# A change to a kernel

A Trainium2 kernel in raw Bass. Each change is traced through the code before it is run; then its result is given, and at the end why.

## The inputs

From the reference program:

~~~python
kernel_name = 'mk_metaformer_d1_conv_nchw1024_r2_1088f7'
~~~

The reference program's inputs, by name, type and shape:

~~~text
x: float32 [4, 512, 24, 24]
L0_conv_global_token: float32 [1, 1, 128]
L0_conv_in_proj_w: float32 [512, 128]
L0_conv_conv_w: float32 [256, 4]
L0_conv_conv_b: float32 [256]
L0_conv_x_proj_w: float32 [40, 256]
L0_conv_dt_proj_w: float32 [256, 8]
L0_conv_dt_proj_b: float32 [256]
L0_conv_A_log: float32 [256, 16]
L0_conv_D: float32 [256]
L0_conv_out_proj_w: float32 [128, 256]
L0_ffn_gate_w: float32 [8, 512]
L0_ffn_w1: float32 [8, 512, 1024]
L0_ffn_w2: float32 [8, 1024, 512]
L0_ffn_w3: float32 [8, 512, 1024]
L0_ffn_sw1: float32 [1, 512, 1024]
L0_ffn_sw2: float32 [1, 1024, 512]
L0_ffn_sw3: float32 [1, 512, 1024]
~~~

## The kernel

This version passes the check below. Parts that the changes do not touch are left out, as marked.

~~~python
import concourse.bass as bass
from concourse import mybir
from contextlib import ExitStack
def kernel_body(nc, x, token, in_w, conv_w, conv_b, xp_w, dtp_w, dtp_b,
                                     A_log, D_skip, out_w, gate_w, w1, w2, w3, sw1, sw2, sw3, out):
    fp32, bf16, i32 = mybir.dt.float32, mybir.dt.bfloat16, mybir.dt.int32
    ALU, ACT, AX = mybir.AluOpType, mybir.ActivationFunctionType, mybir.AxisListType
    ds = bass.ds
    P = 128
    B, C, H, W = x.shape
    R = 2
    RR = R * R
    PIX = H * W
# ... lines 14 to 18 left out
    JC = 6
    HC = H // JC
    CP = HC * W
    T = CP * RR
    NCH = B * JC
    BC = 2 * NS
    E = gate_w.shape[0]
    I = w1.shape[2]
    IK = I // P
    TOK = B * PIX
# ... lines 29 to 43 left out
    xrows = nc.dram_tensor("xrows", (TOK + P, C), fp32, kind="Internal").ap()
# ... lines 45 to 48 left out
    with ctx:
        def sb(name, shape, dt=fp32):
            return ctx.enter_context(nc.sbuf_tensor(name, shape, dt))
        def sem(name):
            return ctx.enter_context(nc.semaphore(name))
        X = sb("X", [P, B * RR, PIX])
# ... lines 55 to 82 left out
        cen, sq, cen2, sq2 = (part(T).rearrange("p (r q) -> p r q", r=RR) for _ in range(4))
# ... lines 84 to 91 left out
        S = [sb(f"S{k}", [3 * BC, T], bf16) for k in range(2)]
        Rm = sb("Rm", [2 * BC, T])
        bcrow = sb("bcrow", [BC, T])
        dtr = sb("dtr", [RANK, T])
        absx = sb("absx", [P, HALF, T])
        relx = sb("relx", [P, HALF, T])
# ... lines 98 to 106 stand in the diff
        sel = sb("sel", [3 * BC, NS, P], bf16)
        Wu = sb("Wu", [P, HALF, TAPS, P])
        Wz = sb("Wz", [P, HALF, P])
        Wx = sb("Wx", [P, HALF, RK + RANK])
# ... lines 111 to 126 left out
        pair = [ctx.enter_context(nc.psum_tensor(f"pair{k}", [P, 2, 512], fp32)) for k in range(3)]
        single = [ctx.enter_context(nc.psum_tensor(f"single{k}", [P, 512], fp32)) for k in range(2)]
        bank = [pair[k // 2][:, k % 2, :] for k in range(6)] + [single[k][:, :] for k in range(2)]
        Yt, Dt = pair[0], pair[2]
        Bb = [bank[2], bank[3]]
        M0, M1 = bank[6], bank[7]
        STAT = T
# ... lines 134 to 138 left out
        s_zero, s_slots = sem("spare_rows_written"), sem("slots_preset")
        s_x0, s_x = sem("x_of_image_0_loaded"), sem("x_loaded")
        s_w = sem("expert_weights_loaded")
        s_w2 = sem("shared_w2_loaded")
# ... lines 143 to 148 stand in the diff
        f_hist = sem("f_hist_copied")
        f_ups, f_zps = sem("f_u_in_psum"), sem("f_z_in_psum")
        f_u, f_zc = sem("f_u_silu"), sem("f_z_copied")
        f_z = sem("f_z_silu")
# ... lines 153 to 161 left out
        m_B = sem("m_B_in_psum")
# ... lines 163 to 169 left out
        b_yd, b_ops, b_x = (sem("b_" + n) for n in "gated out_in_psum residual".split())
        b_mean, b_cen, b_sq, b_var, b_ln, b_rsq = (sem("b_" + n) for n in
                                                   "mean centred squared var ln rsqrt".split())
        b_st = sem("b_variance_copied")
        b_y2 = sem("b_rsqrt_squared")
        b_nw = sem("b_newton_step")
        b_xn = sem("b_normalised")
        b_tr, b_rows, b_lps, b_log = (sem("b_" + n) for n in
                                      "transposed rows_copied logits_in_psum logits".split())
        b_out = [sem("b_rows_stored0"), sem("b_rows_stored1")]
# ... lines 180 to 195 left out
        c_ld = [sem(f"c_sum_loaded{b}") for b in range(B)]
# ... lines 197 to 230 left out
        def after(eng, s, count):
            if not (isinstance(count, int) and count <= 0):
                eng.wait_ge(s, count)
        block = ctx.enter_context(nc.Block())
        def xchunk(b, j):
            return X[:, ds(b * RR, RR), j * CP:(j + 1) * CP] if not isinstance(b, int) else \
                X[:, b * RR:(b + 1) * RR, j * CP:(j + 1) * CP]
        def batches(eng, body):
# ... lines 239 to 241 left out
            body(B - 1, False, True)
        @block.sync
        def _(sp):
# ... lines 245 to 261 left out
            def load_x(b, done):
                sp.dma_start(X[:, b * RR:(b + 1) * RR, :].rearrange("p r q -> p (r q)"),
                             x[b].rearrange("(c r) h w -> c (r h w)", r=RR)).then_inc(done, 16)
            load_x(0, s_x0)
            with nc.allow_non_contiguous_dma(reason="a few vectors of 256 entries"):
                for dst, src in loads:
                    sp.dma_start(dst, src).then_inc(s_in, 16)
            for b in range(1, B):
                load_x(b, s_x)
            for dst, src in weights_of(0, WS0)[0:2]:
                sp.dma_start(dst, src).then_inc(s_w, 16)
            sp.wait_ge(s_const, NCONST)
            sp.dma_start(slots.rearrange("(p t) a -> p (t a)", p=P), tab[:, :, :].rearrange("p t a -> p (t a)")).then_inc(s_slots, 16)
            for rows_of in (xrows, yrows):
                sp.dma_start(rows_of[TOK:TOK + P, :], yd[:, :, :].rearrange("p h t -> p (h t)")[:, 0:C]).then_inc(s_zero, 16)
            def store_c(g, k):
                sp.wait_ge(f_cr, g + 1)
# ... lines 279 to 285 stand in the diff
                    g, k = b * JC + j, j % 2
                    for q in range(NS // CG):
                        G = j * (NS // CG) + q
                        if q == 0:
                            sp.wait_ge(f_cst, 16 * (g + 1))
                            sp.sem_inc(s_sp_passed, 1)
                        if not (first and G < 3):
                            sp.wait_ge(m_hC, NS * g + CG * (q - 2))
                        sp.dma_start(Cs[G % 3][:, :, :].rearrange("p c t -> p (c t)"),
                                     crows[k, q * CG:(q + 1) * CG, :].rearrange("c t -> (c t)").unsqueeze(0)
                                     .to_broadcast([P, CG * T])).then_inc(m_C[G % 3], 16)
                        if q == 1 and not (first and j < 3):
                            store_rows(g - 3, 1 - k)
                        if q == NS // CG - 2 and not (last and j == JC - 1):
# ... lines 300 to 302 left out
            for k in range(2):
                sp.wait_ge(b_out[k], 16 * (NCH // 2 - 2))
            sp.wait_ge(m_du, NCH)
            sp.wait_ge(f_dtu, NCH)
            def load_tile(t, k):
                sp.dma_start(xin[k], xrows[ds(t * P, P), :]).then_inc(t_x[k], 16)
            def store_tile(t, k):
                sp.wait_ge(t_y, t + 1)
                sp.dma_start(yrows[ds(t * P, P), :], yout[k]).then_inc(t_out[k], 16)
# ... lines 312 to 320 left out
            for k in range(2):
                sp.wait_ge(b_out[k], 16 * (NCH // 2))
# ... lines 323 to 325 left out
            for dst, src in weights_of(1, WS1):
                sp.dma_start(dst, src).then_inc(s_w, 16)
# ... lines 328 to 331 left out
            for q in range(2, E + 1):
# ... lines 333 to 338 left out
                for dst, src in weights_of(q, (WS0, WS1)[q % 2]):
                    sp.dma_start(dst, src).then_inc(s_w, 16)
# ... lines 341 to 344 left out
            for b in range(B):
                sp.dma_start(ysum[b], yrows[b * PIX:(b + 1) * PIX, :].rearrange("(j q) c -> q j c", j=JC)).then_inc(c_ld[b], 16)
            for b in range(B):
                for half in range(2):
                    sp.wait_ge(c_x, b * JC + (half + 1) * (JC // 2))
                    lo, hi = half * (H // 2), (half + 1) * (H // 2)
                    sp.dma_start(out[b:b + 1, :, lo:hi, :].rearrange("a (c r) h w -> c (a r) (h w)", r=RR),
                                 X[:, b * RR:(b + 1) * RR, lo * W:hi * W]).then_inc(c_out, 16)
            sp.wait_ge(c_out, 32 * B)
        @block.gpsimd
        def _(pool):
            pool.memset(ident[:, :], 0.0).then_inc(s_const, 1)
            pool.memset(meanw[:, :], 1.0 / C).then_inc(s_const, 1)
# ... lines 358 to 383 left out
            def on_a_count():
                pool.sem_inc(s_passed, 1)
            def softplus_tail(n, g, k):
                if n == 9:
# ... lines 388 to 391 left out
                    pool.tensor_tensor(dt[k][:, :, :], lnx[:, :, :], onex[:, :, :], ALU.subtract).then_inc(f_dt1, 1)
                if n == 10:
                    pool.wait_ge(f_dt1, 2 * g + 1)
                    pool.tensor_tensor(dt[k][:, :, :], dt[k][:, :, :], expx[:, :, :], ALU.add).then_inc(f_dt1, 1)
                if n == 11:
                    pool.wait_ge(f_dt1, 2 * g + 2)
                    pool.tensor_tensor(dt[k][:, :, :], dt[k][:, :, :], relx[:, :, :], ALU.add).then_inc(f_dt, 1)
# ... lines 399 to 402 left out
            def newton(g, stat, st_sem, y2_sem, nw_sem):
                pool.wait_ge(st_sem, g + 1)
                pool.wait_ge(y2_sem, g + 1)
                pool.tensor_tensor(stat[:, 3, :], stat[:, 3, :], stat[:, 0, :], ALU.mult).then_inc(nw_sem, 1)
                pool.wait_ge(nw_sem, 3 * g + 1)
                on_a_count()
                pool.tensor_scalar(stat[:, 3, :], stat[:, 3, :], -0.5, 1.5, ALU.mult, ALU.add).then_inc(nw_sem, 1)
                pool.wait_ge(nw_sem, 3 * g + 2)
                pool.tensor_tensor(stat[:, 3, :], stat[:, 3, :], stat[:, 2, :], ALU.mult).then_inc(nw_sem, 1)
            def history(g, k, start):
                after(pool, f_zps, 2 * (g - 1))
                if start:
                    on_a_count()
                    pool.tensor_copy(seq[k][:, 0:HIST], tokh[:, :]).then_inc(f_hist, 1)
                else:
                    pool.wait_ge(f_seq, g)
                    on_a_count()
                    pool.tensor_copy(seq[k][:, 0:HIST], seq[1 - k][:, T:T + HIST]).then_inc(f_hist, 1)
            def sequence(g, k):
                pool.wait_ge(f_nw, 3 * g + 3)
                after(pool, f_zps, 2 * (g - 1))
                pool.wait_ge(f_cen, g + 1)
                sview = seq[k][:, HIST:].rearrange("p (h a w e) -> p a e h w", h=HC, a=R, w=W)
                cview = cen.rearrange("p (a e) (h w) -> p a e h w", a=R, h=HC)
                rview = st[:, 3, :].rearrange("p (h w) -> p h w", h=HC).unsqueeze(1).to_broadcast([P, R, HC, W])
                for a in range(R):
                    done = pool.tensor_tensor(sview[:, a], cview[:, a], rview, ALU.mult)
                done.then_inc(f_seq, 1)
            def low_part(g, k):
                pool.wait_ge(f_mid, g + 1)
                pool.tensor_tensor(S[k][0:BC, :], Rm[0:BC, :], S[k][0:BC, :], ALU.subtract).then_inc(f_lo, 1)
            def normalise(g):
# ... lines 435 to 440 stand in the diff
            sequence(0, 0)
            history(1, 1, False)
# ... lines 443 to 448 stand in the diff
                for j in range(JC):
# ... lines 450 to 455 stand in the diff
                        pool.wait_ge(m_h, i + 1)
                        G = (NS * j + n) // CG
                        if n % CG == 0:
                            pool.wait_ge(m_C[G % 3], 16 * (b * (NS * JC // CG // 3) + G // 3 + 1))
                        after(pool, m_y, i - RING + 1)
                        pool.tensor_tensor(hC[m], hs[:, (NS * j + n) % HRING, :, :],
                                           Cs[G % 3][:, n % CG, :].unsqueeze(1).to_broadcast([P, HALF, T]),
                                           ALU.mult).then_inc(m_hC, 1)
                        if front1 and n == 4:
                            newton(g + 2, st, f_st, f_y2, f_nw)
                        if front1 and n == 5:
# ... lines 467 to 487 stand in the diff
                for s in range(2):
                    pool.indirect_dma_start(
                        out=slots, out_offset=bass.IndirectOffsetOnAxis(ap=dsti[:, s, g:g + 1], axis=0),
# ... lines 491 to 497 left out
            pool.wait_ge(b_out[0], 16 * (NCH // 2))
            pool.wait_ge(b_out[1], 16 * (NCH // 2))
            def gather(t, k):
                pool.wait_ge(t_xps, t - 1)
                on_a_count()
                pool.tensor_copy(gix[:, k:k + 1], tabi[:, ds(t - SHT, 1)]).then_inc(r_gix, 1)
                pool.wait_ge(r_gix, t - SHT + 1)
                on_a_count()
                pool.indirect_dma_start(out=xin[k], out_offset=None, in_=xrows,
                                        in_offset=bass.IndirectOffsetOnAxis(ap=gix[:, k:k + 1], axis=0)).then_inc(t_g[k], 16)
            def add_rows(t, k):
                after(pool, t_add[1 - k], (t - SHT + k) * 8)
                on_a_count()
                pool.tensor_copy(aix[:, k:k + 1], tabi[:, ds(t - SHT, 1)]).then_inc(r_aix, 1)
                pool.wait_ge(t_y, t + 1)
                pool.wait_ge(r_aix, t - SHT + 1)
                on_a_count()
                pool.indirect_dma_start(out=yrows, out_offset=bass.IndirectOffsetOnAxis(ap=aix[:, k:k + 1], axis=0),
                                        in_=yout[k], in_offset=None, compute_op=ALU.add).then_inc(t_add[k], 16)
# ... lines 517 to 532 left out
        def _(sc):
            nsc = nc.scalar
            sc.wait_ge(s_in, 16 * 14)
            nsc.activation(An[:, :, :], al_raw, ACT.Exp).then_inc(s_setup, 1)
# ... lines 537 to 546 left out
            def z_copy(g, r, h):
# ... lines 548 to 550 left out
                nsc.activation(z[r][:, h, :], M1[:, 0:T], ACT.Copy).then_inc(f_zc, 1)
            def silu_z(g, r):
                sc.wait_ge(f_zc, 2 * g + 2)
                nsc.activation(z[r][:, :, :], z[r][:, :, :], ACT.Silu).then_inc(f_z, 1)
            def bc_hi(g, k):
                sc.wait_ge(f_bcps, g + 1)
                after(sc, m_B, NS * (g - 1))
                nsc.activation(S[k][:, :], M0[0:3 * BC, 0:T], ACT.Copy).then_inc(f_hi, 1)
                after(sc, f_cst, 16 * g)
                nsc.activation(bcrow[:, :], M0[0:BC, 0:T], ACT.Copy).then_inc(f_cr, 1)
                after(sc, f_dtps, 2 * g)
                nsc.activation(dtr[:, :], M0[RK:RK + RANK, 0:T], ACT.Copy).then_inc(f_rank, 1)
            def bc_mid(g, k):
                sc.wait_ge(f_res, g + 1)
                nsc.activation(S[k][0:2 * BC, :], Rm[:, :], ACT.Copy).then_inc(f_mid, 1)
            def abs_relu(g):
                after(sc, f_dt, g)
                for h in range(HALF):
                    sc.wait_ge(f_dtps, 2 * g + h + 1)
                    nsc.activation(absx[:, h, :], (M0, M1)[h][:, 0:T], ACT.Abs, bias=db[:, h:h + 1])
                    nsc.activation(relx[:, h, :], (M0, M1)[h][:, 0:T], ACT.Relu, bias=db[:, h:h + 1])\
                       .then_inc(f_abs, 1)
            def exps(g):
                sc.wait_ge(f_abs, 2 * g + 2)
                nsc.activation(expx[:, :, :], absx[:, :, :], ACT.Exp, scale=-1.0).then_inc(f_exp, 1)
                sc.wait_ge(f_exp, g + 1)
                nsc.activation(onex[:, :, :], expx[:, :, :], ACT.Identity, bias=1.0).then_inc(f_one, 1)
                nsc.preload_act_table_set("natural_log")
                nsc.activation(lnx[:, :, :], expx[:, :, :], ACT.Ln, bias=1.0).then_inc(f_ln1, 1)
                sc.wait_ge(f_one, g + 1)
                nsc.activation(onex[:, :, :], onex[:, :, :], ACT.Copy, bias=-1.0).then_inc(f_e1, 1)
                exp_and_ln()
            def square(g, cen_done, sq_done, src, dst, var_done):
                sc.wait_ge(cen_done, g + 1)
                after(sc, var_done, g)
                nsc.activation(dst, src, ACT.Square).then_inc(sq_done, 1)
            def rsqrt(g, stat, st_sem, ln_sem, rsq_sem, y2_sem, free, count):
                sc.wait_ge(st_sem, g + 1)
                nsc.activation(stat[:, 1, :], stat[:, 0, :], ACT.Ln).then_inc(ln_sem, 1)
                sc.wait_ge(ln_sem, g + 1)
                after(sc, free, count)
                nsc.activation(stat[:, 2, :], stat[:, 1, :], ACT.Exp, scale=-0.5).then_inc(rsq_sem, 1)
                sc.wait_ge(rsq_sem, g + 1)
                nsc.activation(stat[:, 3, :], stat[:, 2, :], ACT.Square).then_inc(y2_sem, 1)
            def front_rsqrt(g):
# ... lines 596 to 605 stand in the diff
                nsc.activation(dst, ps[0:CP, 0:E], ACT.Copy).then_inc(b_log, 1)
            def carry_pair(g, j, q):
                i = NS * g + 2 * q
                s = (NS * j + 2 * q) % HRING
                sc.wait_ge(m_h, i + 2)
                nsc.activation(carry[:, 2 * q:2 * q + 2, :], hs[:, s:s + 2, :, T - 1], ACT.Copy).then_inc(m_carry, 1)
            sc.wait_ge(s_setup, SETUP + 1)
            for h in range(HALF):
                nsc.activation(u[1][:, h, 0:1], M0[:, h:h + 1], ACT.Silu, bias=cb[:, h:h + 1])\
                   .then_inc(s_setup, 1)
            sc.wait_ge(s_setup, SETUP + 4)
            nsc.activation(S[1][:, 0:1], M0[0:3 * BC, 4:5], ACT.Copy)
            nsc.activation(dtr[:, 0:1], M0[RK:RK + RANK, 4:5], ACT.Copy).then_inc(s_setup, 1)
            sc.wait_ge(s_setup, SETUP + 6)
            nsc.activation(S[1][0:2 * BC, 0:1], Rm[:, 0:1], ACT.Copy).then_inc(s_setup, 1)
            sc.wait_ge(s_setup, SETUP + 9)
            for h in range(HALF):
                nsc.activation(absx[:, h, 0:1], M0[:, 12 + h:13 + h], ACT.Abs, bias=db[:, h:h + 1])
                nsc.activation(relx[:, h, 0:1], M0[:, 12 + h:13 + h], ACT.Relu, bias=db[:, h:h + 1])\
                   .then_inc(s_setup, 1)
            sc.wait_ge(s_setup, SETUP + 11)
            nsc.activation(expx[:, :, 0:1], absx[:, :, 0:1], ACT.Exp, scale=-1.0).then_inc(s_setup, 1)
            sc.wait_ge(s_setup, SETUP + 12)
            nsc.activation(onex[:, :, 0:1], expx[:, :, 0:1], ACT.Identity, bias=1.0)
            nsc.activation(lnx[:, :, 0:1], expx[:, :, 0:1], ACT.Ln, bias=1.0).then_inc(s_setup, 1)
            sc.wait_ge(s_setup, TOKEN_DONE)
            exp_and_ln()
            for g in range(2):
                square(g, f_cen, f_sq, cen, sq, f_var)
                front_rsqrt(g)
            silu_u(0, 0)
            exp_and_ln()
            bc_hi(0, 0)
            z_copy(0, 0, 0)
# ... lines 640 to 647 stand in the diff
                    front = not (last and j == JC - 1)
# ... lines 649 to 654 stand in the diff
                            sc.wait_ge(f_dt, g + 1)
                        after(sc, m_h, i - AHEAD + 1)
                        for h in range(HALF):
                            a = nsc.activation(dA[(NS * j + n) % AHEAD][:, h, :], dt[k][:, h, :], ACT.Exp,
                                               scale=An[:, h, n:n + 1])
                        a.then_inc(m_dA, 1)
                        if n % 2 == 0:
                            if n >= HRING:
# ... lines 663 to 669 stand in the diff
                                silu_u(g + 1, 1 - k)
                            silu_z(g, j % 3)
                            exp_and_ln()
                        if front1 and n == 7:
                            front_rsqrt(g + 2)
# ... lines 675 to 681 stand in the diff
                            z_copy(g + 1, (j + 1) % 3, 1)
                        if front and n == 12:
# ... lines 684 to 701 stand in the diff
                if isinstance(t, int) and t == 0:
                    sc.wait_ge(b_yd, NCH)
                nsc.activation(xT[k].rearrange("p r t -> p (r t)"), bank[4][:, :], ACT.Copy).then_inc(t_xT, 1)
            def silu(t, q):
                sc.wait_ge(t_h, 2 * t + q + 1)
                if not (isinstance(t, int) and t == 0):
                    sc.wait_ge(t_act, 2 * t + q - 1)
                nsc.activation(sil[q], bank[q][:, :], ACT.Silu).then_inc(t_silu, 1)
            def y_copy(t, k, routed=False):
                sc.wait_ge(t_yps, t + 1)
                if isinstance(t, int) and t in (SHT, SHT + 1):
                    sc.wait_ge(t_out[k], 16 * (SHT // 2))
                elif not (isinstance(t, int) and t < 2):
# ... lines 715 to 718 left out
                nsc.activation(yout[k], bank[7][:, :], ACT.Copy).then_inc(t_y, 1)
            def tile(t, k, behind, ahead, routed=False):
# ... lines 721 to 724 left out
                if behind:
# ... lines 726 to 736 left out
            logits(NCH - 1, M1)
# ... lines 738 to 740 left out
            nsc.activation(rt[1], rt[0], ACT.Exp).then_inc(r_exp, 1)
# ... lines 742 to 754 left out
        def _(v):
# ... lines 756 to 776 left out
            nv.tensor_tensor(Rm[:, 0:1], M0[0:2 * BC, 4:5], S[1][0:2 * BC, 0:1], ALU.subtract).then_inc(s_setup, 1)
            v.wait_ge(s_setup, SETUP + 7)
            nv.tensor_tensor(S[1][0:BC, 0:1], Rm[0:BC, 0:1], S[1][0:BC, 0:1], ALU.subtract).then_inc(s_setup, 1)
            v.wait_ge(s_setup, SETUP + 13)
            nv.scalar_tensor_tensor(out=onex[:, :, 0], in0=onex[:, :, 0], scalar=-1.0, in1=expx[:, :, 0],
                                    op0=ALU.add, op1=ALU.subtract).then_inc(s_setup, 1)
            v.wait_ge(s_setup, SETUP + 14)
            nv.tensor_tensor(lnx[:, :, 0], lnx[:, :, 0], onex[:, :, 0], ALU.subtract).then_inc(s_setup, 1)
            v.wait_ge(s_setup, SETUP + 15)
            nv.tensor_tensor(lnx[:, :, 0], lnx[:, :, 0], relx[:, :, 0], ALU.add).then_inc(s_setup, 1)
# ... lines 787 to 789 left out
            for h in range(HALF):
                last = nv.tensor_scalar(h0[:, :, h], M0[:, 16:16 + NS], lnx[:, h, 0:1], None, ALU.mult)
            last.then_inc(s_setup, 1)
            def variance(g, stat, var_sem, st_sem, nw_sem, ps, eps):
                v.wait_ge(var_sem, g + 1)
                after(v, nw_sem, 3 * g)
                nv.tensor_scalar(stat[:, 0, :], ps, eps, None, ALU.add).then_inc(st_sem, 1)
            def front_variance(g, ps):
                variance(g, st, f_var, f_st, f_nw, ps, EPS_C)
            def back_variance(g, ps):
                variance(g, st2, b_var, b_st, b_nw, ps, EPS_T)
            def centre(g, b, j, mean_sem, done, dst, ps, free, count):
                v.wait_ge(mean_sem, g + 1)
                after(v, free, count)
                nv.tensor_tensor(dst, xchunk(b, j), ps.unsqueeze(1).to_broadcast([P, RR, CP]),
                                 ALU.subtract).then_inc(done, 1)
            def residue(g, k):
# ... lines 807 to 809 left out
                after(v, f_mid, g)
                after(v, f_lo, g)
                nv.tensor_tensor(Rm[:, :], M0[0:2 * BC, 0:T], S[k][0:2 * BC, :], ALU.subtract).then_inc(f_res, 1)
            def gate_y(g, r):
                v.wait_ge(m_y, NS * (g + 1))
# ... lines 815 to 835 stand in the diff
                    g, k = b * JC + j, j % 2
                    front = not (last and j == JC - 1)
                    front1 = not (last and j >= JC - 2)
                    front0 = not (last and j >= JC - 3)
                    late = not (first and j < 2)
                    behind = not (first and j == 0)
                    bb, bj = (b if j else b - 1), (j - 1) % JC
                    for n in range(NS):
                        i = NS * g + n
                        m = (NS * j + n) % HRING
                        stat = Bb[n % 2][:, STAT:STAT + CP]
# ... lines 847 to 858 stand in the diff
                        nv.tensor_tensor(Dt[:, :, 0:T], dtu[k][:, :, :],
                                         Bb[n % 2][:, 0:T].unsqueeze(1).to_broadcast([P, HALF, T]),
                                         ALU.mult).then_inc(m_dBu, 1)
                        if behind and n == 3:
# ... lines 863 to 870 stand in the diff
                        after(v, m_carry, NPAIR * g + (n - HRING) // 2 + 1)
                        for h in range(HALF):
                            init = (h0 if j == 0 else carry)[:, n, h:h + 1]
                            scan = nv.tensor_tensor_scan(hs[:, m, h, :], dA[(NS * j + n) % AHEAD][:, h, :],
                                                         Dt[:, h, 0:T], init, ALU.mult, ALU.add)
                        scan.then_inc(m_h, 1)
# ... lines 877 to 884 stand in the diff
                ins.then_inc(r_ch, 1)
                v.wait_ge(r_ch, step[0])
            Lv = Lg[:, :, :]
# ... lines 888 to 891 left out
            def wide(t):
                return t.unsqueeze(2).to_broadcast([CP, NCH, E])
# ... lines 894 to 897 left out
            def softmax_and_greater():
# ... lines 899 to 901 left out
                link(nv.reduce_max(mx, Lv, AX.X))
                link(nv.tensor_tensor(g3(q0), Lv, wide(mx), ALU.subtract))
                v.wait_ge(r_exp, 1)
                link(nv.reduce_sum(mx, g3(q1), AX.X))
                link(nv.reciprocal(mx, mx))
                link(nv.tensor_tensor(g3(q1), g3(q1), wide(mx), ALU.mult))
                for e in range(E):
                    s_e = g3(q1)[:, :, e:e + 1].to_broadcast([CP, NCH, E])
                    link(nv.tensor_tensor(c4[:, :, e, :], g3(q1), s_e, ALU.is_gt))
                link(nv.reduce_sum(g3(q2), c4, AX.X))
            def choose():
                for e in range(E):
                    s_e = g3(q1)[:, :, e:e + 1].to_broadcast([CP, NCH, E])
                    link(nv.tensor_tensor(c4[:, :, e, :], g3(q1), s_e, ALU.is_equal))
                    link(nv.tensor_tensor(c4[:, :, e, :], c4[:, :, e, :],
                                          low[:, e, :].unsqueeze(1).to_broadcast([CP, NCH, E]), ALU.mult))
                link(nv.reduce_sum(g3(q3), c4, AX.X))
                link(nv.tensor_tensor(q2, q2, q3, ALU.add))
# ... lines 920 to 964 left out
            def tables():
# ... lines 966 to 973 left out
                link(nv.tensor_scalar(twait[:, :], tset[:, :], 48.0, 32.0, ALU.mult, ALU.add))
# ... lines 975 to 977 left out
            def gate(t, q, routed):
# ... lines 979 to 984 left out
                else:
                    nv.tensor_tensor(act[q], sil[q], bank[2 + q][:, :], ALU.mult).then_inc(t_act, 1)
            def actT_copy(t, q):
# ... lines 988 to 990 left out
                nv.tensor_copy(actT[q].rearrange("p k t -> p (k t)"), bank[5 + q][:, :]).then_inc(t_aT, 1)
# ... lines 992 to 1016 left out
            for g in range(NCH):
                b, j = g // JC, g % JC
                v.wait_ge(c_ps, g + 1)
                xv = xchunk(b, j)
                nv.tensor_tensor(xv, xv, bank[g % 8][:, 0:T].rearrange("p (r q) -> p r q", r=RR), ALU.add).then_inc(c_x, 1)
        @block.tensor
        def _(pe):
# ... lines 1024 to 1036 left out
            for r in range(RR):
                last = te.transpose(bank[3][:, 256 + r * E:256 + (r + 1) * E], gw_raw[:, r::RR], ident[0:E, 0:E])
            last.then_inc(s_setup, 1)
            pe.wait_ge(s_setup, SETUP)
            for h in range(HALF):
                last = mm(M0[:, h:h + 1], Wu[:, h, TAPS - 1, :], tokh[:, HIST - 1:HIST], start=True, stop=True)
            last.then_inc(s_setup, 1)
            pe.wait_ge(s_setup, SETUP + 3)
            for h in range(HALF):
                last = mm(M0[0:RK + RANK, 4:5], Wx[:, h, :], u[1][:, h, 0:1], start=(h == 0), stop=(h == HALF - 1))
            last.then_inc(s_setup, 1)
            pe.wait_ge(s_setup, SETUP + 8)
            for h in range(HALF):
                last = mm(M0[:, 12 + h:13 + h], Wd[:, h, :], dtr[:, 0:1], start=True, stop=True)
            last.then_inc(s_setup, 1)
            pe.wait_ge(s_setup, SETUP + 17)
            for n in range(NS):
                last = mm(M0[:, 16 + n:17 + n], sel[:, n, :], S[1][:, 0:1], start=True, stop=True)
            last.then_inc(s_setup, 1)
            def mean_of(x4, done, ps):
                for r in range(RR):
                    last = mm(ps, meanw[:, :], x4[:, r, :], start=(r == 0), stop=(r == RR - 1))
                last.then_inc(done, 1)
            def u_taps(g, k, h, two, done):
                for tap in (2 * two, 2 * two + 1):
                    last = mm((M0, M1)[h][:, 0:T], Wu[:, h, tap, :], seq[k][:, tap:tap + T],
                              start=(tap == 0), stop=(tap == TAPS - 1))
                if done:
                    last.then_inc(f_ups, 1)
            def u_second(g, k, two):
                if two == 0:
                    pe.wait_ge(f_seq, g + 1)
                    pe.wait_ge(f_hist, g + 1)
                    after(pe, f_abs, 2 * g)
                    after(pe, b_rows, g - 3)
                u_taps(g, k, 1, two, two == 1)
            def u_first(g, k, two):
# ... lines 1074 to 1080 stand in the diff
            def projections(g, k):
                pe.wait_ge(f_u, 2 * g + 2)
                for h in range(HALF):
                    last = mm(M0[0:RK + RANK, 0:T], Wx[:, h, :], u[k][:, h, :], start=(h == 0), stop=(h == HALF - 1))
# ... lines 1085 to 1089 left out
            def dt_product(g):
                pe.wait_ge(f_hi, g + 1)
                pe.wait_ge(f_cr, g + 1)
                pe.wait_ge(f_rank, g + 1)
                pe.wait_ge(f_res, g + 1)
                mm(M0[:, 0:T], Wd[:, 0, :], dtr[:, :], start=True, stop=True).then_inc(f_dtps, 1)
                pe.wait_ge(f_zc, 2 * g + 2)
# ... lines 1097 to 1103 stand in the diff
                last.then_inc(b_ops, 1)
            def row_transposes(g):
                pe.wait_ge(b_xn, g + 1)
                after(pe, b_rows, g)
                for r in range(RR):
                    last = te.transpose(M1[0:CP, r * P:(r + 1) * P], cen2[:, r, :], ident[:, :])
                last.then_inc(b_tr, 1)
            def gate_logits(g, ps):
                for r in range(RR):
                    last = mm(ps[0:CP, 0:E], cen2[:, r, :], gT[:, r, :], start=(r == 0), stop=(r == RR - 1))
                last.then_inc(b_lps, 1)
            pe.wait_ge(s_setup, TOKEN_DONE)
            pe.wait_ge(s_x0, 16)
            for g in range(2):
                mean_of(xchunk(0, g), f_mean, bank[g][:, 0:CP])
            mean_of(xchunk(0, 2), f_mean, bank[4][:, 0:CP])
            for g in range(2):
                pe.wait_ge(f_sq, g + 1)
                mean_of(sq, f_var, bank[2 + g][:, 0:CP])
# ... lines 1123 to 1132 left out
            pe.wait_ge(f_st, 2)
            pe.wait_ge(s_x, 16 * (B - 1))
            def spread(g, j, n):
                mm(Bb[n % 2][:, 0:T], sel[:, n, :], S[j % 2][:, :], start=True, stop=True).then_inc(m_B, 1)
            def add_y(g, n):
                pe.wait_ge(m_hC, NS * g + n + 1)
                if n == 0:
                    after(pe, b_yd, g)
# ... lines 1141 to 1150 left out
            def batch(b, first, last):
                for j in range(JC):
                    g, k = b * JC + j, j % 2
                    front = not (last and j == JC - 1)
                    front1 = not (last and j >= JC - 2)
                    front0 = not (last and j >= JC - 3)
                    late = not (first and j < 2)
                    behind = not (first and j == 0)
                    bb, bj = (b if j else b - 1), (j - 1) % JC
                    for n in range(NS):
                        stat = Bb[n % 2][:, STAT:STAT + CP]
# ... lines 1162 to 1170 stand in the diff
                        if front0 and n == 8:
# ... lines 1172 to 1180 stand in the diff
                        elif front:
                            if n == NS - 2:
                                pe.wait_ge(f_lo, g + 2)
                            spread(g + 1, j + 1, n + 2 - NS)
                        if n < 3:
                            if behind:
# ... lines 1187 to 1193 left out
                        if front and n < 2:
                            u_first(g + 1, 1 - k, n)
                        if front and n == 3:
                            projections(g + 1, 1 - k)
                        if front and n == 5:
                            z_second(g + 1, 1 - k)
                        if front and n == 7:
                            dt_product(g + 1)
# ... lines 1202 to 1211 stand in the diff
            batches(pe, batch)
            for n in range(NS - 3, NS):
                add_y(NCH - 1, n)
            pe.wait_ge(b_rows, NCH - 2)
            pe.wait_ge(b_sq, NCH - 1)
            mean_of(sq2, b_var, M1[:, 0:CP])
            out_product(NCH - 1)
            pe.wait_ge(b_st, NCH - 1)
            row_transposes(NCH - 2)
            pe.wait_ge(b_rows, NCH - 1)
            gate_logits(NCH - 2, M1)
            pe.wait_ge(b_log, NCH - 1)
            pe.wait_ge(b_x, NCH)
            mean_of(xchunk(B - 1, JC - 1), b_mean, M1[:, 0:CP])
            def counts():
                pe.wait_ge(r_ch, R_CHOSEN)
                mm(bank[5][0:CP, 0:NCH * E], tri[:, :], rt[3], start=True, stop=True)
                mm(bank[6][0:CP, 0:NCH * E], one96[:, :], rt[3], start=True, stop=True).then_inc(r_ps, 1)
            def x_transpose(t, k, routed=False):
# ... lines 1231 to 1234 left out
                if not (isinstance(t, int) and t == 0):
                    pe.wait_ge(t_xT, t)
                for r in range(RR):
                    last = te.transpose(bank[4][:, r * P:(r + 1) * P], xin[k][:, r * P:(r + 1) * P], ident[:, :])
                last.then_inc(t_xps, 1)
            def set_of(t, routed):
                return pe.value_load(toff[0:1, ds(t, 1)], min_val=0, max_val=SETW) if routed else 0
            def up(t, k, routed):
                off = set_of(t, routed)
                if routed:
                    loaded = pe.value_load(twait[0:1, ds(t, 1)], min_val=32, max_val=32 + 48 * E)
                    pe.wait_ge(s_w, loaded)
                pe.wait_ge(t_xT, t + 1)
                for q in range(2):
                    if not (isinstance(t, int) and t == 0):
# ... lines 1250 to 1297 left out
            pe.wait_ge(b_rows, NCH)
# ... lines 1299 to 1348 left out
~~~

## The check

Each version is built for the chip and then run in the instruction-level simulator with its race detector on. The run must end, and the outputs must be finite and agree with the reference within bounds. A version can fail by a data race, a semaphore race, a deadlock, NaN or inf, wrong values, a read of memory that it has not written, or a refusal by the build. The simulator fills memory that was never written with NaN and refuses most reads of bytes that still belong to an earlier tile.

## Change 1, to the kernel above

~~~diff
--- before.py
+++ after.py
@@ -98,9 +98,12 @@
         expx = sb("expx", [P, HALF, T])
         lnx = absx
         onex = sb("onex", [P, HALF, T])
+        mcp = sb("mcp", [P, CP])
+        mcp2 = sb("mcp2", [P, CP])
+        ocp = sb("ocp", [P, T])
         st = sb("st", [P, 4, CP])
         st2 = sb("st2", [P, 4, CP])
-        rows = [sb(f"rows{k}", [CP, C]) for k in range(2)]
+        rows = sb("rows", [CP, C])
         carry = sb("carry", [P, NS, HALF])
         h0 = sb("h0", [P, NS, HALF])
         tokh = sb("tokh", [P, HIST])
@@ -143,6 +146,7 @@
         f_mean, f_cen, f_sq, f_var, f_ln, f_rsq = (sem("f_" + n) for n in
                                                    "mean centred squared var ln rsqrt".split())
         f_st = sem("f_variance_copied")
+        f_mc, b_mc, b_oc = sem("f_mean_copied"), sem("b_mean_copied"), sem("b_out_copied")
         f_y2 = sem("f_rsqrt_squared")
         f_nw = sem("f_newton_step")
         f_seq = sem("f_seq_written")
@@ -279,7 +283,7 @@
                 sp.dma_start(crows[k], bcrow[NS:BC, :]).then_inc(f_cst, 16)
             def store_rows(g, k):
                 sp.wait_ge(b_rows, g + 1)
-                sp.dma_start(xrows[ds(g * CP, CP), :], rows[k][:, :]).then_inc(b_out[k], 16)
+                sp.dma_start(xrows[ds(g * CP, CP), :], rows[:, :]).then_inc(b_out[k], 16)
             store_c(0, 0)
             def batch(b, first, last):
                 for j in range(JC):
@@ -435,6 +439,22 @@
                 pool.wait_ge(b_nw, 3 * g + 3)
                 pool.tensor_tensor(cen2, cen2, st2[:, 3, :].unsqueeze(1).to_broadcast([P, RR, CP]),
                                    ALU.mult).then_inc(b_xn, 1)
+            def centre(b, j, mean, mc_sem, copied, done, dst, free, count):
+                pool.wait_ge(mc_sem, copied)
+                after(pool, free, count)
+                pool.tensor_tensor(dst, xchunk(b, j), mean[:, :].unsqueeze(1).to_broadcast([P, RR, CP]),
+                                   ALU.subtract).then_inc(done, 1)
+            def front_centre(g, b, j):
+                centre(b, j, mcp, f_mc, g - 1, f_cen, cen, f_seq, g)
+            def back_centre(g, b, j):
+                centre(b, j, mcp2, b_mc, g + 1, b_cen, cen2, b_lps, g)
+            def residual(g, b, j):
+                pool.wait_ge(b_oc, g + 1)
+                ov = ocp[:, :].rearrange("p (h a w e) -> p a e h w", h=HC, a=R, w=W)
+                for a in range(R):
+                    xv = X[:, ds(b * RR + a * R, R), j * CP:(j + 1) * CP].rearrange("p e (h w) -> p e h w", h=HC)
+                    done = pool.tensor_tensor(xv, xv, ov[:, a], ALU.add)
+                done.then_inc(b_x, 1)
             pool.wait_ge(s_in, 16 * 14)
             history(0, 0, True)
             newton(0, st, f_st, f_y2, f_nw)
@@ -443,6 +463,7 @@
             newton(1, st, f_st, f_y2, f_nw)
             sequence(1, 1)
             low_part(0, 0)
+            front_centre(2, 0, 2)
             for n in range(NS):
                 softplus_tail(n, 0, 0)
             def batch(b, first, last):
@@ -450,6 +471,9 @@
                     g, k = b * JC + j, j % 2
                     front = not (last and j == JC - 1)
                     front1 = not (last and j >= JC - 2)
+                    front0 = not (last and j >= JC - 3)
+                    behind = not (first and j == 0)
+                    bb, bj = (b if j else b - 1), (j - 1) % JC
                     for n in range(NS):
                         i = NS * g + n
                         m = n % RING
@@ -467,21 +491,30 @@
                             history(g + 2, k, j == JC - 2)
                             sequence(g + 2, k)
                         if not (first and j < 2):
-                            if n == 6:
+                            if n == 7:
                                 newton(g - 2, st2, b_st, b_y2, b_nw)
-                            if n == 7:
+                            if n == 8:
                                 normalise(g - 2)
-                        if front and n == 8:
+                        if front and n == 6:
                             low_part(g + 1, 1 - k)
                         if front:
                             softplus_tail(n, g + 1, 1 - k)
+                        if behind and n == 11:
+                            residual(g - 1, bb, bj)
+                        if front0 and n == 13:
+                            front_centre(g + 3, b if j < JC - 3 else b + 1, (j + 3) % JC)
+                        if behind and n == 14:
+                            back_centre(g - 1, bb, bj)
             batches(pool, batch)
             pool.wait_ge(m_h, NS * NCH)
             dst, src = weights_of(0, WS0)[2]
             pool.dma_start(dst, src).then_inc(s_w2, 16)
-            for g in (NCH - 2, NCH - 1):
-                newton(g, st2, b_st, b_y2, b_nw)
-                normalise(g)
+            newton(NCH - 2, st2, b_st, b_y2, b_nw)
+            normalise(NCH - 2)
+            residual(NCH - 1, B - 1, JC - 1)
+            back_centre(NCH - 1, B - 1, JC - 1)
+            newton(NCH - 1, st2, b_st, b_y2, b_nw)
+            normalise(NCH - 1)
             pool.wait_ge(r_place, 1)
             pool.wait_ge(s_slots, 16)
             for g in range(NCH):
@@ -596,10 +629,18 @@
                 rsqrt(g, st, f_st, f_ln, f_rsq, f_y2, f_seq, g)
             def back_rsqrt(g):
                 rsqrt(g, st2, b_st, b_ln, b_rsq, b_y2, b_xn, g)
+            def mean_copy(g, dst, ps, mean_sem, mc_sem, cen_sem):
+                sc.wait_ge(mean_sem, g + 1)
+                after(sc, cen_sem, g)
+                nsc.activation(dst[:, :], ps, ACT.Copy).then_inc(mc_sem, 1)
+            def out_copy(g):
+                sc.wait_ge(b_ops, g + 1)
+                after(sc, b_x, g)
+                nsc.activation(ocp[:, :], M0[:, 0:T], ACT.Copy).then_inc(b_oc, 1)
             def rows_copy(g, k):
                 sc.wait_ge(b_tr, g + 1)
-                after(sc, b_out[k], ((g - k) // 2) * 16 if isinstance(g, int) else (g - k) * 8)
-                nsc.activation(rows[k][:, :], M1[0:CP, :], ACT.Copy).then_inc(b_rows, 1)
+                after(sc, b_out[1 - k], (g + k) * 8)
+                nsc.activation(rows[:, :], M1[0:CP, :], ACT.Copy).then_inc(b_rows, 1)
             def logits(g, ps):
                 sc.wait_ge(b_lps, g + 1)
                 dst = Lg[:, g, :] if isinstance(g, int) else Lg[:, ds(g, 1), :].rearrange("p a e -> p (a e)")
@@ -640,8 +681,8 @@
             bc_mid(0, 0)
             z_copy(0, 0, 1)
             abs_relu(0)
+            mean_copy(2, mcp, bank[4][:, 0:CP], f_mean, f_mc, f_cen)
             exps(0)
-            square(2, f_cen, f_sq, cen, sq, f_var)
             def batch(b, first, last):
                 for j in range(JC):
                     g, k = b * JC + j, j % 2
@@ -649,6 +690,8 @@
                     front1 = not (last and j >= JC - 2)
                     front0 = not (last and j >= JC - 3)
                     late = not (first and j < 2)
+                    behind = not (first and j == 0)
+                    behind2 = not (first and j < 2)
                     for n in range(NS):
                         i = NS * g + n
                         if n == 0:
@@ -663,7 +706,11 @@
                                 carry_pair(g, j, (n - HRING) // 2)
                             elif not (first and j == 0):
                                 carry_pair(g - 1, (j - 1) % JC, (n + NS - HRING) // 2)
-                        if late and n == 3:
+                        if front1 and n == 1:
+                            square(g + 2, f_cen, f_sq, cen, sq, f_var)
+                        if behind2 and n == 2:
+                            mean_copy(g - 2, mcp2, Bb[1][:, STAT:STAT + CP], b_mean, b_mc, b_cen)
+                        if late and n == 5:
                             square(g - 2, b_cen, b_sq, cen2, sq2, b_var)
                         if n == 6:
                             if front:
@@ -675,7 +722,7 @@
                         if front and n == 8:
                             bc_hi(g + 1, 1 - k)
                             z_copy(g + 1, (j + 1) % 3, 0)
-                        if late and n == 9:
+                        if late and n == 11:
                             back_rsqrt(g - 2)
                         if front and n == 10:
                             bc_mid(g + 1, 1 - k)
@@ -684,18 +731,21 @@
                             abs_relu(g + 1)
                         if front and n == 13:
                             exps(g + 1)
-                        if late and n == 14:
+                        if front0 and n == 13:
+                            mean_copy(g + 3, mcp, Bb[0][:, STAT:STAT + CP], f_mean, f_mc, f_cen)
+                        if behind and n == 14:
+                            out_copy(g - 1)
+                        if late and n == 15:
                             rows_copy(g - 2, k)
-                        if n == 15:
-                            if front0:
-                                square(g + 3, f_cen, f_sq, cen, sq, f_var)
-                            if late:
-                                logits(g - 2, M0)
+                            logits(g - 2, M0)
             batches(sc, batch)
+            mean_copy(NCH - 2, mcp2, Bb[1][:, STAT:STAT + CP], b_mean, b_mc, b_cen)
             square(NCH - 2, b_cen, b_sq, cen2, sq2, b_var)
             back_rsqrt(NCH - 2)
+            out_copy(NCH - 1)
             rows_copy(NCH - 2, 0)
             logits(NCH - 2, M1)
+            mean_copy(NCH - 1, mcp2, M1[:, 0:CP], b_mean, b_mc, b_cen)
             square(NCH - 1, b_cen, b_sq, cen2, sq2, b_var)
             def xT_copy(t, k):
                 sc.wait_ge(t_xps, t + 1)
@@ -815,21 +865,12 @@
                 v.wait_ge(f_z, g + 1)
                 after(v, b_ops, g)
                 nv.tensor_tensor(yd[:, :, :], Yt[:, :, 0:T], z[r][:, :, :], ALU.mult).then_inc(b_yd, 1)
-            def residual(g, b, j):
-                v.wait_ge(b_ops, g + 1)
-                ov = M0[:, 0:T].rearrange("p (h a w e) -> p a e h w", h=HC, a=R, w=W)
-                for a in range(R):
-                    xv = X[:, ds(b * RR + a * R, R), j * CP:(j + 1) * CP].rearrange("p e (h w) -> p e h w", h=HC)
-                    done = nv.tensor_tensor(xv, xv, ov[:, a], ALU.add)
-                done.then_inc(b_x, 1)
             v.wait_ge(s_setup, TOKEN_DONE)
             v.wait_ge(s_x0, 16)
             for g in range(2):
                 centre(g, 0, g, f_mean, f_cen, cen, bank[g][:, 0:CP], f_seq, g)
                 front_variance(g, bank[2 + g][:, 0:CP])
             residue(0, 0)
-            centre(2, 0, 2, f_mean, f_cen, cen, bank[4][:, 0:CP], f_seq, 2)
-            v.wait_ge(f_cen, 3)
             v.wait_ge(s_x, 16 * (B - 1))
             def batch(b, first, last):
                 for j in range(JC):
@@ -847,12 +888,8 @@
                         v.wait_ge(m_B, i + 1)
                         if front1 and n == 2:
                             front_variance(g + 2, stat)
-                        if late and n == 4:
+                        if late and n == 6:
                             back_variance(g - 2, stat)
-                        if front0 and n == 10:
-                            centre(g + 3, b if j < JC - 3 else b + 1, (j + 3) % JC, f_mean, f_cen, cen, stat, f_seq, g + 3)
-                        if behind and n == 14:
-                            centre(g - 1, bb, bj, b_mean, b_cen, cen2, stat, b_lps, g - 1)
                         if n == 0:
                             v.wait_ge(f_dtu, g + 1)
                         after(v, m_h, i)
@@ -863,8 +900,6 @@
                             gate_y(g - 1, (j - 1) % 3)
                         if front and n == 5:
                             residue(g + 1, 1 - k)
-                        if behind and n == 11:
-                            residual(g - 1, bb, bj)
                         v.wait_ge(m_dBu, i + 1)
                         v.wait_ge(m_dA, i + 1)
                         after(v, m_hC, i - HRING + 1)
@@ -877,8 +912,6 @@
             batches(v, batch)
             back_variance(NCH - 2, M1[:, 0:CP])
             gate_y(NCH - 1, (NCH - 1) % 3)
-            residual(NCH - 1, B - 1, JC - 1)
-            centre(NCH - 1, B - 1, JC - 1, b_mean, b_cen, cen2, M1[:, 0:CP], b_lps, NCH - 1)
             step = [0]
             def link(ins):
                 step[0] += 1
@@ -1074,7 +1107,7 @@
                 if two == 0:
                     after(pe, f_abs, 2 * g)
                     after(pe, b_log, g - 3)
-                    after(pe, b_x, g - 2)
+                    after(pe, b_oc, g - 2)
                 u_taps(g, k, 0, two, two == 1)
             def z_product(g, k, h):
                 mm(M1[:, 0:T], Wz[:, h, :], seq[k][:, HIST:HIST + T], start=True, stop=True).then_inc(f_zps, 1)
@@ -1097,7 +1130,7 @@
                 mm(M1[:, 0:T], Wd[:, 1, :], dtr[:, :], start=True, stop=True).then_inc(f_dtps, 1)
             def out_product(g):
                 pe.wait_ge(b_yd, g + 1)
-                after(pe, b_x, g)
+                after(pe, b_oc, g)
                 after(pe, b_log, g - 1)
                 for h in range(HALF):
                     last = mm(M0[:, 0:T], Wo[:, h, :], yd[:, h, :], start=(h == 0), stop=(h == HALF - 1))
@@ -1162,9 +1195,9 @@
                         pe.wait_ge(m_dBu, NS * g + n + 1)
                         if front1 and n == 0:
                             pe.wait_ge(f_sq, g + 3)
-                            after(pe, b_cen, g - 1)
+                            pe.wait_ge(f_mc, g + 1)
                             mean_of(sq, f_var, stat)
-                        if late and n == 2:
+                        if late and n == 4:
                             pe.wait_ge(b_sq, g - 1)
                             pe.wait_ge(f_st, g + 3 if front1 else NCH)
                             mean_of(sq2, b_var, stat)
@@ -1172,9 +1205,9 @@
                             after(pe, b_st, g - 1)
                             pe.wait_ge(f_st, g + 3)
                             mean_of(xchunk(b if j < JC - 3 else b + 1, (j + 3) % JC), f_mean, stat)
-                        if behind and n == 12:
+                        if behind and n == 13:
                             pe.wait_ge(b_x, g)
-                            pe.wait_ge(f_cen, g + 4 if front0 else NCH)
+                            after(pe, b_mc, g - 1)
                             mean_of(xchunk(bb, bj), b_mean, stat)
                         if n < NS - 2:
                             spread(g, j, n + 2)
@@ -1202,10 +1235,11 @@
                         if behind and n == 9:
                             after(pe, f_abs, 2 * g + 4 if front else 2 * NCH)
                             out_product(g - 1)
-                        if late and n == 10:
+                        if late and n == 11:
                             after(pe, f_abs, 2 * g + 4 if front else 2 * NCH)
                             row_transposes(g - 2)
                         if late and n == 12:
+                            pe.wait_ge(b_oc, g)
                             gate_logits(g - 2, M0)
                         if front1 and n >= 14:
                             u_second(g + 2, k, n - 14)
~~~

### Trace

1. Hunks in order.
- Buffers: `mcp`, `mcp2`, `ocp` are added, and `rows` goes from two buffers to one.
- Semaphores: `f_mc`, `b_mc`, `b_oc` are added.
- SP: `store_rows` reads the single `rows`.
- Pool: gains `front_centre`, `back_centre` and `residual`. Hooks move: newton to 7, normalise to 8, `low_part` to 6, then residual 11, front centre 13, back centre 14. The tail is reordered.
- ACT: gains `mean_copy` and `out_copy`; `rows_copy` has a new wait; the squares go to n 1 and 5, back_rsqrt to 11, rows and logits to 15.
- Vector: loses centre(2), both loop centres and residual; back_variance moves to 6.
- PE: `b_x` waits on M0 become `b_oc`; sq2's mean moves to 4, the residual mean to 13 (so Bb[1]), row transposes to 11; gate_logits waits `b_oc`.

2. Single `rows`. For G=0 the wait is 0. For G=1, k=1, it is b_out[0] >= 16, which is store 0. For G=2, k=0, it is b_out[1] >= 16, which is store 1. For G=5, it is b_out[0] >= 48, stores 0, 2, 4. Each is exactly the previous store. SP issues store G-1 in trip G+2 at q=1, while ACT copies G in that trip at n=15, so there is no cycle. At the tail `rows_copy(NCH-2, 0)` needs store NCH-3. SP's last loop store is NCH-4, so that store lies in left-out lines and its position cannot be confirmed.

3. `f_mc` counts. mean_copy(2) gives 1, and mean_copy(g+3) in trip 0 gives 2, so copy G gives G-1. front_centre(G) waits `g - 1` = G-1, which matches. PE at n=0 of trip g waits `f_mc` >= g+1, which is copy g+2, before rewriting the stat columns of Bb[0]. These bytes are protected.

4. `b_mc` counts. PE writes mean g-1 in trip g at n=13 into Bb[1]. ACT copies it in trip g+1 at n=2, and back_centre(g-1) waits `b_mc` >= g. PE's next write there waits `b_mc` >= g-1, the copy of g-2. mcp2 is reused only after `b_cen`. cen2 is reused after `b_lps` >= g-1, meaning gate_logits(g-2). All agree.

5. Does Pool waiting in trip g at n=14 for ACT in trip g+1 at n=2 deadlock? Pool has issued hC through 16g+14. ACT needs `f_dt` >= g+2 (Pool n=11, done), `f_cen` >= g+4 (Pool n=13, done), and a carry at m_h >= 16g+20-HRING. Vector may reach m_h = 16g+15+HRING. HRING is not printed, but any value from 3 up suffices, and the pairs code implies an even ring. No cycle appears.

6. Trip g, the other waits:
- Pool n=6 waits ACT n=10 (`f_mid`).
- Pool n=7 waits ACT n=11.
- Pool n=11 waits ACT n=14 (`b_oc`).
- PE n=9 waits ACT n=12.
- PE n=11 waits Pool n=8.
- PE n=12 waits ACT n=14.
- PE n=13 waits Pool n=11.

ACT is the leader throughout. Its carry at n=14 needs m_h >= 16g+16-HRING; PE has spread index 14 before its n=12 wait, and Pool has hC 11. The chain unwinds.

7. The `f_cen` semaphore now has two writers. Vector gives 1 and 2, Pool gives 3 onward. Pool's third follows `sequence(1, 1)`, which waits `f_cen` >= 2. Ordered.

8. Removal of `centre(2...)` and `v.wait_ge(f_cen, 3)`. bank[4] is the first half of Dt, and Vector's first Dt write would overwrite the mean ACT reads. Pool's `front_centre(2, 0, 2)` waits `f_mc` before its softplus, and Vector waits `f_dtu` >= 1 at n=0. The `f_dtu` producer is left out, but a product with dt must follow `f_dt`. It closes on that chain.

9. M0. ACT's out_copy reads M0 after `b_ops`. PE gate_logits waits `b_oc` >= g, u_first waits `b_oc` >= g-1, and out_product waits `b_oc`. Every later PE write of M0 is held. No Vector reader of M0 fits in between: residue(g+1) precedes dt_product through `f_res`. The new ACT reader is the only one there. M1's rows go through `b_tr` and `b_rows`; u_second(g+2) waits `b_rows` >= g-1. Closed.

10. Operands. Pool's new operations read X, mcp, mcp2 and ocp, all SBUF, so the ban on GpSimd touching PSUM is kept; the ACT copies exist for that. ocp is written before its first read by `b_oc`. X is updated by Pool residual, and back_centre reads it after `b_mc`, which implies `b_x`.

11. The Bb banks: who now shares them? Before the change, Bb[0] and Bb[1] had one reader, Vector, and in the trips PE wrote only after `pe.wait_ge(m_dBu, NS * g + n + 1)`. As stat reads sat before the dBu product in the strict-order Vector queue, that wait covered stat reads too: PE and a reader were never in one bank together. Now ACT runs `mean_copy(g + 3, mcp, Bb[0][:, STAT:STAT + CP], ...)`.

12. Run trip 0. PE at n=10 has `m_dBu` >= 11, issues mean_of into Bb[0] (giving `f_mean`), and next issues `spread(g, j, n + 2)`, index 12, into Bb[0] columns 0:T. ACT waits only on `f_mean` and `f_cen`; the copy can start just as spread 12 writes the bank. Vector's dBu for n=12 then reads Bb[0] after `m_B`, with nothing against ACT either. PE's `f_mc` wait comes only at n=0 of the next trip.

13. Same for Bb[1]: mean g-1 at PE n=13, then `spread` of 15 into Bb[1], then next-trip spreads 1, 3, 5, while ACT at n=2 copies with only `b_mean` and `b_cen` held. Columns STAT onward and 0:T are disjoint bytes, but the Trainium skill's PSUM page states that two engines in one bank and quadrant at once collide whatever the addresses, reads against reads included, and that ordering must be by bank. All 128 partitions are used, so the quadrants coincide.

14. Does any other wait order it? ACT's `after(sc, m_h, i - AHEAD + 1)` only looks backward, and nothing makes PE wait for `f_mc` before spread 12 or 14. The printed initial code puts means in separate banks 0, 1 and 4, and variances in 2 and 3, which fits a bank-granular discipline.

15. Weighing. Counts, buffers and the wait graph hold in the printed lines. The tail store of rows NCH-3 is unseen. The unsettled danger is ACT in Bb[0] and Bb[1] beside PE's spreads and Vector's products, first met in batch 0, trip 0, around n=10 to 13. The forecast is a PSUM bank conflict. A pass would need the detector to judge only overlapping bytes, which `f_mc` and `b_mc` do protect.

Verdict before the run: it fails with a data race (chance of passing: 36 in 100).

### Result

The version failed with a data race.

~~~text
PsumBankConflict: PSUM bank conflict (core 0): Activation READ(pair1) and the earlier PE WRITE(pair1) both use PSUM bank 2, partitions 0-31, and nothing orders them: the earlier instruction is PE instruction #121 and engine Activation is only synchronized with PE instructions through #120.
Prior Instruction I-10562 :  PE Matmult out=[dt.float32@pair1_set:[[1024, 128], [1, 384]]] in=[dt.bfloat16@S0_set:[[384, 96], [1, 384]], dt.bfloat16@sel_set+1280:[[2048, 96], [1, 128]]] start_tensor_calc=True stop_tensor_calc=True tile_size=(128, 128) tile_position=(0, 0)  update:S[m_B_in_psum]++1
Current Instruction I-3836 : ACT Activation wait:S[f_centred]>=3 out=[dt.float32@mcp_set:[[96, 128], [1, 96]]] in=[dt.float32@pair1_set+384:[[1024, 128], [1, 96]], 0, 1, 0] func=ActivationFunctionType.Copy  update:S[f_mean_copied]++1
~~~

## Trying a fix

Steps 12 and 13 name this fault. `f_centred` >= 3 marks `mean_copy(3, ...)` of trip 0; the offset 1280 = 10 * 128 makes PE #121 spread 10, issued at PE n = 8. PE must wait for each copy before its next spread, so ACT must copy earlier.

~~~diff
--- before.py
+++ after.py
@@ -692,5 +692,4 @@
                     late = not (first and j < 2)
                     behind = not (first and j == 0)
-                    behind2 = not (first and j < 2)
                     for n in range(NS):
                         i = NS * g + n
@@ -709,6 +708,4 @@
                         if front1 and n == 1:
                             square(g + 2, f_cen, f_sq, cen, sq, f_var)
-                        if behind2 and n == 2:
-                            mean_copy(g - 2, mcp2, Bb[1][:, STAT:STAT + CP], b_mean, b_mc, b_cen)
                         if late and n == 5:
                             square(g - 2, b_cen, b_sq, cen2, sq2, b_var)
@@ -728,17 +725,17 @@
                             bc_mid(g + 1, 1 - k)
                             z_copy(g + 1, (j + 1) % 3, 1)
+                        if front0 and n == 10:
+                            mean_copy(g + 3, mcp, Bb[0][:, STAT:STAT + CP], f_mean, f_mc, f_cen)
                         if front and n == 12:
                             abs_relu(g + 1)
                         if front and n == 13:
                             exps(g + 1)
-                        if front0 and n == 13:
-                            mean_copy(g + 3, mcp, Bb[0][:, STAT:STAT + CP], f_mean, f_mc, f_cen)
                         if behind and n == 14:
                             out_copy(g - 1)
+                            mean_copy(g - 1, mcp2, Bb[1][:, STAT:STAT + CP], b_mean, b_mc, b_cen)
                         if late and n == 15:
                             rows_copy(g - 2, k)
                             logits(g - 2, M0)
             batches(sc, batch)
-            mean_copy(NCH - 2, mcp2, Bb[1][:, STAT:STAT + CP], b_mean, b_mc, b_cen)
             square(NCH - 2, b_cen, b_sq, cen2, sq2, b_var)
             back_rsqrt(NCH - 2)
@@ -1206,8 +1203,9 @@
                             pe.wait_ge(f_st, g + 3)
                             mean_of(xchunk(b if j < JC - 3 else b + 1, (j + 3) % JC), f_mean, stat)
+                            pe.wait_ge(f_mc, g + 2)
                         if behind and n == 13:
                             pe.wait_ge(b_x, g)
-                            after(pe, b_mc, g - 1)
                             mean_of(xchunk(bb, bj), b_mean, stat)
+                            pe.wait_ge(b_mc, g)
                         if n < NS - 2:
                             spread(g, j, n + 2)
~~~

PE holds spreads 10 and 15 until `f_mc` >= g + 2 and `b_mc` >= g, so Vector's later reads are ordered too. ACT copies at n = 10 and, after `out_copy`, n = 14; what PE needs before each mean comes from earlier ACT work. The new risk is a cycle through left-out lines. The single `rows` buffer still needs store NCH - 3, whose place in the SP tail is unseen. A pass is more likely than not. Chance of passing: 69 in 100.

The patched version passed the check.

The run confirms the added waits and the earlier copies, with no deadlock; it was not on a chip. The patch cures the fault, giving up the overlap of the mean copies with later spreads. "ACT must copy earlier" is not shown: PE's waits alone might do, since `AHEAD` and `HRING` are not printed. From trip 1 on, the kept `pe.wait_ge(f_mc, g + 1)` at n=0 adds nothing. No hunk was tested alone.

## Why change 1 failed

The Trainium skill's PSUM page decides it: accesses by two engines are to be ordered by bank and quadrant, not by bytes.

Before the change Vector read the mean at n=10, after `v.wait_ge(m_B, i + 1)`, and PE's next spread into `Bb[0]` waited for that step's `m_dBu`.

On a chip, the page measured `PSUM_COLLISION` and wrong read data where such accesses overlap in time, disjoint columns included.

The trace in hindsight. The forecast was right. Steps 11 to 13 decided it: ACT had become a reader of both `Bb` banks beside PE's spreads.

Step 12 has the right trip but the wrong step and spread index: "PE at n=10 has `m_dBu` >= 11, issues mean_of" and "index 12". The code says `if front0 and n == 8`, so PE has `m_dBu` >= 9 there and the next spread into `Bb[0]` is index 10. Step 14 is true of spreads 12 and 14, but it leaves out spread 10, which the message names.

Step 15's doubt whether disjoint columns matter is settled: the checker goes by bank. Step 13's pair in `Bb[1]` is the same fault, not reached because the first conflict stopped the run; the patched version orders it too.

Step 4 is one trip off in a clause: the next mean written into `Bb[1]` after mean g-1 comes in trip g+1 and waits `b_mc` >= g, the copy of g-1. The protection it claims for those bytes holds. Steps 2 and 8 rested on left-out lines (the tail store, the `f_dtu` producer); the patched version ran to the end with both as they were.

To carry over. When a PSUM read moves from one engine to another, check for the new reader every wait that ordered the old one against the other engines' accesses in that bank and quadrant, reads included, here `m_B` and `m_dBu`; the producer's own semaphore does not cover the next matmul into the bank.
